# A change to a kernel

A Trainium2 kernel in raw Bass. Each change is traced through the code before it is run; then its result is given, and at the end why.

## The inputs

From the reference program:

~~~python
kernel_name = 'mk_cond_resid_d4_seqx_r8_0f8b9c'
~~~

The reference program's inputs, by name, type and shape:

~~~text
x: float32 [8, 128, 512]
itok_B_0_23: int32 [8]
itok_B_0_15: int32 [8]
itok_B_3_7: int32 [8]
itok_Bx16_0_63: int32 [8, 16]
itok_B_207_1644: int32 [8]
L0_cond_W: float32 [512, 512]
L0_cond_b: float32 [512]
L0_cond_lora_As: float32 [32, 512, 16]
L0_cond_lora_Bs: float32 [32, 16, 512]
L1_cond_weight: float32 [16, 512, 512]
L2_cond_A: float32 [8, 512, 16]
L2_cond_B: float32 [8, 16, 512]
L3_cond_Wq: float32 [4096, 512]
L3_cond_Wk: float32 [1024, 512]
L3_cond_Wv: float32 [1024, 512]
L3_cond_Wo: float32 [512, 4096]
L3_cond_q_norm_w: float32 [128]
L3_cond_k_norm_w: float32 [128]
L3_cond_k_cache: float32 [64, 32, 8, 128]
L3_cond_v_cache: float32 [64, 32, 8, 128]
~~~

## The kernel

This version passes the check below. Parts that the changes do not touch are left out, as marked.

~~~python
from contextlib import ExitStack
import numpy as np
import concourse.bass as bass
from concourse import mybir
ALU = mybir.AluOpType
ACT = mybir.ActivationFunctionType
F32 = mybir.dt.float32
F32R = mybir.dt.float32r
I32 = mybir.dt.int32
P = 128
B = 8
HID = 512
KT = HID // P
RANK = 16
SLOTS0, SLOTS1, SLOTS2 = 32, 16, 8
HQ, HK, D = 32, 8, 128
GROUP = HQ // HK
PAGES, PSIZE, NPP = 64, 32, 16
CACHE = NPP * PSIZE
CCH = CACHE // P
CH = CCH + 1
KEYS = CACHE + P
ROWS_PER_PAGE = PSIZE // CCH
UNITS = HK * B
WQKV = GROUP * D + 2 * D
WCOLS = KT * WQKV + GROUP * HID
WCH = WCOLS // B
AHEAD = B + 1
BLOCK = 32
NB = P // BLOCK
# ... lines 31 to 34 left out
NEG = -1e30
# ... lines 36 to 41 left out
def build(nc, x, x_t, ids0, ids1, ids2, table, lens, w0_t, bias0, lora_a, lora_b, w1_t, w2_b, w2_a,
          w_qkvo, q_norm, k_norm, k_rows, v_rows, inv_freq, row_in_table, ident_in, out):
    ctx = ExitStack()
    with ctx:
        def sem(name):
            return ctx.enter_context(nc.semaphore(name))
        def sb(name, shape, dt=F32, scope=ctx):
            return scope.enter_context(nc.sbuf_tensor(name, shape, dt))
        def pb(name, shape, scope=ctx):
# ... lines 51 to 53 left out
        w_raw = sb("w_raw", [P, 2, WCH])
# ... lines 55 to 59 left out
        ident = sb("ident", [P, P])
        pos = sb("pos", [P, CACHE])
        len_f = sb("len_f", [P, B])
        row_id = sb("row_id", [P, UNITS], I32)
        neg_half = sb("neg_half", [P, GROUP + 1])
        x_s = sb("x_s", [P, 2, HID], F32R)
        k_raw = sb("k_raw", [P, CCH * D])
# ... lines 67 to 70 left out
        w_raw_in = sem("w_raw_in")
        w_split = sem("w_split")
        w_rounded = sem("w_rounded")
        x_s_in, k_in, v_in = sem("x_s_in"), sem("k_in"), sem("v_in")
        k_row_set, v_row_set, row_id_set = sem("k_row_set"), sem("v_row_set"), sem("row_id_set")
        tables_in = sem("tables_in")
        def w_home(chunk):
# ... lines 78 to 83 stand in the diff
            hi = w_hi_flat[:, bass.ds(w_home(chunk), WCH)]
            lo = w_lo_flat[:, bass.ds(w_home(chunk), WCH)]
            return nc.gpsimd.tensor_tensor(lo, raw, hi.bitcast(F32), ALU.subtract)
        with ExitStack() as p1:
# ... lines 88 to 150 left out
            tab8_set, pool_step, arg_set, trig_done, tables_set = (
                psem(s) for s in ("tab8_set", "pool_step", "arg_set", "trig_done", "tables_set"))
            w_first_in = [psem(f"w_first_in_{which}") for which in ("even", "odd")]
# ... lines 154 to 159 stand in the diff
            key_sum = sb("key_sum", [P, D], scope=p2)
            junk = sb("junk", [P, GROUP + 1, D], scope=p2)
            sq = sb("sq", [P, GROUP + 1], scope=p2)
            var = sb("var", [P, GROUP + 1], scope=p2)
            rstd = sb("rstd", [P, GROUP + 1], scope=p2)
            q_gain = sb("q_gain", [P, GROUP], scope=p2)
            kt_hi = sb("kt_hi", [P, 2 * KEYS], F32R, scope=p2)
            kt_lo = sb("kt_lo", [P, 2 * KEYS], F32R, scope=p2)
            qt_hi = sb("qt_hi", [P, GROUP * P], F32R, scope=p2)
            qt_lo = sb("qt_lo", [P, GROUP * P], F32R, scope=p2)
            v_next = sb("v_next", [P, 2 * D], scope=p2)
# ... lines 171 to 180 stand in the diff
            ps_s = pb("ps_s", [P, 3 * 512], p2)
            ps_x = pb("ps_x", [P, 512], p2)
            ps_o0 = pb("ps_o0", [P, 512], p2)
            ps_q = pb("ps_q", [P, 512], p2)
            ps_kv = pb("ps_kv", [P, 512], p2)
            ps_o1 = pb("ps_o1", [P, 512], p2)
            ps_o = (ps_o0, ps_o1)
            def psem(name):
                return ctx.enter_context(nc.semaphore(name))
            mask_set = psem("mask_set")
# ... lines 191 to 196 left out
            kc_turned, kc_hi_out, kc_lo_out = psem("kc_turned"), psem("kc_hi_out"), psem("kc_lo_out")
            vn_out, vn_moved = psem("vn_out"), psem("vn_moved")
            scores, low_done, exp_done, inv_done, prob_done = (psem(s) for s in ("scores", "low_done", "exp_done", "inv_done", "prob_done"))
            blocks_turned = psem("blocks_turned")
            pt_in = [psem(f"pt_in_{j}") for j in range(NB)]
            pv_done, ot_hi_out, ot_lo_out = psem("pv_done"), psem("ot_hi_out"), psem("ot_lo_out")
            out_proj, y_added, out_in = psem("out_proj"), psem("y_added"), psem("out_in")
            MIDDLE = KEYS - (512 - P)
            CUTS = ((KEYS - MIDDLE, KEYS), (0, KEYS - MIDDLE)), ((0, MIDDLE), (MIDDLE, KEYS))
# ... lines 206 to 211 stand in the diff
                return P + (h % 2) * KEYS
            with nc.Block() as block:
                @block.sync
                def _(sp):
                    def first_input(i, s, first=False):
                        e, at = 2 * i + s, slot(s)
                        if not first:
                            sp.wait_ge(l0_done, e - 1)
                            sp.nop(nofuse=True)
                        if not first:
                            sp.dma_start(xbt[:, at, :], one(x_t, e)).then_inc(xt_in[at], 16)
                        id0 = sp.value_load(ids[0:1, 0, bass.ds(e, 1)], min_val=0, max_val=SLOTS0 - 1)
                        sp.dma_start(a0[:, at, :, :], one(lora_a, id0)).then_inc(ab0_in[at], 16)
                        sp.dma_start(b0[0:RANK, at, :], one(lora_b, id0)).then_inc(ab0_in[at], 16)
                        if not first:
                            sp.wait_ge(x1_out, e - 1)
                            sp.nop(nofuse=True)
                        sp.dma_start(xb[:, at, :], one(x, e)).then_inc(x_in[at], 16)
                    def second_weights(i, s, first=False):
                        e, at = 2 * i + s, slot(s)
                        if not first:
                            sp.wait_ge(l1_done, e - 1)
                            sp.nop(nofuse=True)
# ... lines 235 to 254 left out
                    sp.dma_start(ident[:, :], ident_in).then_inc(ident_in_place, 16)
# ... lines 256 to 266 left out
                    with sp.Fori(1, B // 2 - 1) as i:
# ... lines 268 to 271 left out
                    sp.wait_ge(xt_stored, 16)
                    sp.dma_start(x_s[:, :, :].bitcast(F32), xt_dram[0:1, :, :, :].rearrange("a p s c -> p (a s) c")).then_inc(x_s_in, 16)
                    def next_input(u):
# ... lines 275 to 290 stand in the diff
                        sp.dma_start(out[bass.ds(u & 7, 1), :, :].rearrange("a p c -> p (a c)"),
                                     y[:, bass.ds(u & 7, 1), :].rearrange("p a c -> p (a c)")).then_inc(out_in, 16)
                    def step(n, inputs, weights, finished, first=False):
# ... lines 294 to 312 stand in the diff
                    step(UNITS - 2, False, False, True)
                    step(UNITS - 1, False, False, True)
                    store_out(UNITS - 2)
                    store_out(UNITS - 1)
                    sp.wait_ge(out_in, 16 * B)
                @block.gpsimd
                def _(pool):
                    steps = [0]
                    def step(ins):
                        steps[0] += 1
                        ins.then_inc(pool_step, 1)
                        pool.wait_ge(pool_step, steps[0])
                    nc.gpsimd.iota(pos[:, :], [[1, CCH], [CCH, P]], base=0, channel_multiplier=0,
# ... lines 326 to 333 left out
                    step(nc.gpsimd.iota(row_f[:, :], [[0, B]], base=0, channel_multiplier=1,
# ... lines 335 to 354 left out
                    nc.gpsimd.tensor_scalar(wk_signed[:, D // 2:], wk_row[:, D // 2:], -1.0, None, ALU.mult).then_inc(arg_set, 1)
                    pool.wait_ge(row_id_set, 1)
                    for row, row_set, raw, rows, arrived in ((k_row, k_row_set, k_raw, k_rows, k_in), (v_row, v_row_set, v_raw, v_rows, v_in)):
                        nc.gpsimd.tensor_copy(row[:, :], row_id[:, 0:1]).then_inc(row_set, 1)
                        pool.wait_ge(row_set, 1)
                        nc.gpsimd.indirect_dma_start(
                            raw[:, :], None, rows, bass.IndirectOffsetOnAxis(row[:, 0:1], axis=0)).then_inc(arrived, 16)
                    def load_chunk(j, at):
                        pool.dma_start(w_raw[:, at, :], one(w_qkvo, 2 * j + at)).then_inc(w_first_in[at], 16)
                    def split_chunk(j, at):
# ... lines 365 to 367 left out
                        weight_high(nc.gpsimd.tensor_copy, c, w_raw[:, at, :]).then_inc(w_rounded, 1)
                        pool.wait_ge(w_rounded, c + 1)
                        weight_low(c, w_raw[:, at, :]).then_inc(w_split, 1)
                    load_chunk(0, 0)
                    load_chunk(0, 1)
                    with pool.Fori(0, (AHEAD - 1) // 2 - 1) as j:
                        for at in (0, 1):
                            split_chunk(j, at)
                            pool.wait_ge(w_split, 2 * j + at + 1)
# ... lines 377 to 379 left out
                    pool.wait_ge(w_split, AHEAD - 2)
# ... lines 381 to 383 left out
                    def gather(u, row, row_set, raw, rows, arrived):
                        pool.wait_ge(arrived, 16 * u)
                        pool.nop(nofuse=True)
                        nc.gpsimd.tensor_copy(row[:, :], row_id[:, bass.ds(u, 1)]).then_inc(row_set, 1)
                        pool.wait_ge(row_set, u + 1)
                        pool.nop(nofuse=True)
                        nc.gpsimd.indirect_dma_start(
                            raw[:, :], None, rows, bass.IndirectOffsetOnAxis(row[:, 0:1], axis=0)).then_inc(arrived, 16)
                    def next_keys(u):
                        pool.wait_ge(kc_turned, u)
                        gather(u, k_row, k_row_set, k_raw, k_rows, k_in)
                    def next_values(u):
                        pool.wait_ge(pv_done, 2 * u)
                        gather(u, v_row, v_row_set, v_raw, v_rows, v_in)
                    def sum_queries(u, first=False):
# ... lines 399 to 401 left out
                        nc.gpsimd.tensor_tensor(rot[:, 0:GROUP, :], rot_a[:, 0:GROUP, :], rot_b[:, 0:GROUP, :], ALU.add).then_inc(q_summed, 1)
# ... lines 403 to 405 left out
                    def move_new_value(u, values):
                        pool.wait_ge(vn_out, u + 1)
                        if values:
# ... lines 409 to 436 stand in the diff
                        return nc.scalar.activation(dst, src, ACT.Copy)
                    act.dma_start(ids[:, 0, :], ids0).then_inc(ids_in, 16)
                    def input_high(i, s, first=False):
# ... lines 440 to 442 left out
                        copy(xbt_hi[:, :], xbt[:, slot(s), :]).then_inc(xt_hi_out, 1)
# ... lines 444 to 448 left out
                    def first_turned(e, first=False):
# ... lines 450 to 452 left out
                        copy(x1t[:, :], ps_t1[:, :]).then_inc(t1_out, 1)
                    def second_turned(e, first=False):
# ... lines 455 to 457 left out
                        copy(x2t[:, :], ps_t2[:, :]).then_inc(t2_out, 1)
                    def second_low_rank(e, first=False):
# ... lines 460 to 462 left out
                        copy(h2[:, :], ps_h2[0:RANK, 0:P]).then_inc(h2_out, 1)
                    def third_turned(e, first=False):
# ... lines 465 to 467 left out
                        copy(x3t[:, 0, :], ps_t3[:, :]).then_inc(t3_hi, 1)
# ... lines 469 to 488 left out
                    for k in range(KT):
                        act.wait_ge(w0_in[k], 16)
                        copy(w0_hi[:, k, :], w0_raw[:, k, :]).then_inc(w0_hi_out, 1)
# ... lines 492 to 503 left out
                    nc.scalar.activation(exp_warm[:, :], ident[:, 0:1], ACT.Exp)
                    def copy(dst, src):
                        return nc.scalar.activation(dst, src, ACT.Copy)
# ... lines 507 to 515 left out
                        act.wait_ge(kv_proj, u + 1)
                        square(ps_kv[:, 0:D], GROUP)
                    def scale_key(u):
# ... lines 519 to 529 stand in the diff
                        copy(keys_of(kt_hi, u, CACHE, KEYS), ps_kv[:, 2 * D:3 * D]).then_inc(qt_hi_out, 1)
                    def out_high(u, pair, first=False):
                        act.wait_ge(pv_done, 2 * u + pair + 1)
                        if not first:
                            act.wait_ge(out_proj, u)
                        copy(ot_hi[:, pair * PAIR:(pair + 1) * PAIR], ps_o[pair][:, 0:PAIR]).then_inc(ot_hi_out, 1)
                    def new_value(u, first=False):
                        if not first:
                            act.wait_ge(vn_moved, u - 1)
                        copy(next_value(u), ps_kv[:, D:2 * D]).then_inc(vn_out, 1)
                    def exps(n, h):
                        act.wait_ge(low_done, GROUP * n + h + 1)
                        nc.scalar.activation(prob[:, h, :], prob[:, h, :], ACT.Exp, bias=low[:, h:h + 1], scale=-1.0,
                                             accum_out=total[:, h:h + 1]).then_inc(exp_done, 1)
# ... lines 544 to 550 stand in the diff
                        normalize(n, 1)
# ... lines 552 to 587 stand in the diff
                def _(pe):
                    def turn(dst, src, done):
                        for k in range(KT):
                            mm = nc.tensor.transpose(dst[:, k * P:(k + 1) * P], src[:, k * P:(k + 1) * P], ident[:, :])
                        mm.then_inc(done, 1)
# ... lines 593 to 597 left out
                    def base(e, first=False):
                        pe.wait_ge(xt_lo_out, e + 1)
                        for k in range(KT):
# ... lines 601 to 603 left out
                            mm = three(ps_l0[:, :], (xbt_hi[:, cut], xbt_lo[:, cut]), (w0_hi[:, k, :], w0_lo[:, k, :]), k == 0, False)
                        mm.then_inc(base_done, 1)
                    def lora_in(i, s):
                        at = slot(s)
                        pe.wait_ge(ab0_in[at], 32 * turns_of_slot(i, s))
                        for k in range(KT):
                            mm = nc.tensor.matmul(ps_h0[0:RANK, 0:P], a0[:, at, k, :], xbt[:, at, k * P:(k + 1) * P],
                                                  start=(k == 0), stop=(k == KT - 1))
                        mm.then_inc(h0_done, 1)
# ... lines 613 to 615 left out
                    def layer_1(i, s):
# ... lines 617 to 619 left out
                        for k in range(KT):
                            mm = nc.tensor.matmul(ps_l1[:, :], x1t[:, k * P:(k + 1) * P], w1[:, at, k, :],
                                                  start=(k == 0), stop=(k == KT - 1))
                        mm.then_inc(l1_done, 1)
                    def layer_2_in(i, s):
# ... lines 625 to 627 left out
                        for k in range(KT):
                            mm = nc.tensor.matmul(ps_h2[0:RANK, 0:P], b2[:, at, k, :], x2t[:, k * P:(k + 1) * P],
                                                  start=(k == 0), stop=(k == KT - 1))
                        mm.then_inc(h2_done, 1)
# ... lines 632 to 667 left out
                    with pe.Fori(1, B // 2 - 1) as i:
# ... lines 669 to 672 left out
                    def weight_rows(unit, at, size):
                        home = ((unit >> 3) & 1) * WCOLS + at
                        return w_hi_flat[:, bass.ds(home, size)], w_lo_flat[:, bass.ds(home, size)]
                    def project(dst, u, at, size, products=range(3 * KT)):
                        for i in products:
                            k = i // 3
                            w, w_rest = weight_rows(u, k * WQKV + at, size)
                            mm = nc.tensor.matmul(dst, x_s[:, int(i % 3 == 2), k * P:(k + 1) * P], w_rest if i % 3 == 1 else w,
                                                  start=i == 0, stop=i == 3 * KT - 1)
                        return mm
                    def project_queries(u, first=False):
                        pe.wait_ge(x_s_in, 16 * (u + 1))
                        if not first:
                            pe.wait_ge(w_split, ((u >> 3) << 3) + B)
                            pe.wait_ge(qt_lo_out, u)
                        project(ps_q[:, :], u, 0, GROUP * D).then_inc(q_proj, 1)
                    def project_new_key(u, first=False):
# ... lines 690 to 701 stand in the diff
                        pe.wait_ge(key_scaled, u + 1)
                        for h in range(GROUP):
                            nc.tensor.transpose(ps_q[:, h * P:(h + 1) * P], rot[:, h, :], ident[:, :])
                        nc.tensor.transpose(ps_kv[:, 2 * D:3 * D], rot[:, GROUP, :], ident[:, :]).then_inc(rot_turned, 1)
                    def score_pair(n, pair):
                        pe.wait_ge(low_done, GROUP * n + 2 * pair)
                        heads = 2 * pair, 2 * pair + 1
                        def part(h, piece):
                            lo, hi = CUTS[h % 2][piece]
                            q = qt_hi[:, h * P:(h + 1) * P], qt_lo[:, h * P:(h + 1) * P]
                            return three(ps_s[:, score_slot(h) + lo:score_slot(h) + hi], q,
                                         (keys_of(kt_hi, n, lo, hi), keys_of(kt_lo, n, lo, hi)), True, True)
                        for h in heads:
# ... lines 715 to 721 stand in the diff
                            pe.wait_ge(pt_in[j], 16 * NB * (u + 1))
# ... lines 723 to 775 stand in the diff
                    def rest(dst, src, high):
                        return nc.vector.tensor_tensor(dst, src, high.bitcast(F32), ALU.subtract)
                    def input_low(i, s):
                        dve.wait_ge(xt_hi_out, 2 * i + s + 1)
                        rest(xbt_lo[:, :], xbt[:, slot(s), :], xbt_hi[:, :]).then_inc(xt_lo_out, 1)
                    def third_turned(e):
                        dve.wait_ge(t3_hi, e + 1)
                        rest(x3t[:, 1, :], ps_t3[:, :], x3t[:, 0, :]).then_inc(t3_lo, 1)
                    def first_sum(i, s):
                        dve.wait_ge(l0_done, 2 * i + s + 1)
                        dve.wait_ge(x_in[slot(s)], 16 * turns_of_slot(i, s))
                        nc.vector.tensor_tensor(x1[:, slot(s), :], ps_l0[:, :], xb[:, slot(s), :], ALU.add).then_inc(x1_out, 1)
                    def second_sum(e, at):
                        dve.wait_ge(l1_done, e + 1)
                        nc.vector.tensor_tensor(x2[:, at, :], ps_l1[:, :], x1[:, at, :], ALU.add).then_inc(x2_out, 1)
                    def third_sum(e, at, first=False):
# ... lines 792 to 794 left out
                        nc.vector.tensor_tensor(x3[:, :], ps_l2[:, :], x2[:, at, :], ALU.add).then_inc(x3_out, 1)
                    def keep_sum(e):
                        dve.wait_ge(x3_out, e + 1)
                        nc.vector.tensor_copy(y[:, bass.ds(e, 1), :].rearrange("p a c -> p (a c)"), x3[:, :]).then_inc(y_out, 1)
                    def rotary_tables(w, signed, cs, sn):
                        half = D // 2
                        def wide(w, cut):
                            return w[:, cut].rearrange("p (b d) -> p b d", b=1).broadcast_to([P, B, half])
                        for here, there in ((slice(0, half), slice(half, D)), (slice(half, D), slice(0, half))):
                            nc.vector.tensor_tensor(cs[:, :, here], cos_t[:, :, :], wide(w, here), ALU.mult)
                            ins = nc.vector.tensor_tensor(sn[:, :, here], sin_t[:, :, :], wide(signed, there), ALU.mult)
# ... lines 806 to 824 left out
                    for k in range(KT):
                        dve.wait_ge(w0_hi_out, k + 1)
                        rest(w0_lo[:, k, :], w0_raw[:, k, :], w0_hi[:, k, :]).then_inc(w0_lo_out, 1)
# ... lines 828 to 830 left out
                    nc.vector.tensor_scalar(tab8[:, :], tab_i[:, :], float(ROWS_PER_PAGE), None, ALU.mult).then_inc(tab8_set, 1)
                    dve.wait_ge(tab8_set, 1)
                    nc.vector.tensor_tensor(
                        row_id[:, :].rearrange("p (g b) -> p g b", g=HK), part_row[:, :].rearrange("p (g b) -> p g b", g=HK),
                        tab8[:, :].rearrange("p (g b) -> p g b", g=1).broadcast_to([P, HK, B]), ALU.add).then_inc(row_id_set, 1)
                    layers(0, 0, l2=False)
                    layers(0, 1, second=True)
                    with dve.Fori(1, B // 2 - 1) as i:
                        layers(i, 0)
                        layers(i, 1)
                    layers(B // 2 - 1, 0, input_next=False)
                    dve.wait_ge(trig_done, 1)
                    rotary_tables(wq_row, wq_signed, cos_q, sin_q)
# ... lines 844 to 852 stand in the diff
                        for o in (0, D // 2):
                            yield slice(o, o + D // 2), slice(D // 2 - o, D - o), table[:, bass.ds(u & 7, 1), o:o + D // 2].broadcast_to([P, heads, D // 2])
                    def rotate_queries(u, first=False):
# ... lines 856 to 859 left out
                        nc.vector.tensor_tensor(rot_a[:, 0:GROUP, :], q, cos_q[:, bass.ds(u & 7, 1), :].broadcast_to([P, GROUP, D]), ALU.mult)
                    def rotate_queries_rest(u):
                        q = ps_q[:, :].rearrange("p (h d) -> p h d", h=GROUP)
                        for here, there, sines in halves(u, sin_q, GROUP):
                            ins = nc.vector.tensor_tensor(rot_b[:, 0:GROUP, here], q[:, :, there], sines, ALU.mult)
                        ins.then_inc(q_rotated, 1)
                    def variances(u, first=False):
# ... lines 867 to 870 left out
                        nc.vector.tensor_scalar(var[:, :], sq[:, :], 1.0 / D, EPS, ALU.mult, ALU.add).then_inc(var_done, 1)
                    def rotate_key(u, first=False):
# ... lines 873 to 875 left out
                        nc.vector.tensor_tensor(rot_a[:, GROUP:, :], key, cos_k[:, bass.ds(u & 7, 1), :], ALU.mult)
                        for here, there, sines in halves(u, sin_k, 1):
                            ins = nc.vector.tensor_tensor(rot_b[:, GROUP:, here], key[:, :, there], sines, ALU.mult)
                        ins.then_inc(key_rotated, 1)
                        dve.wait_ge(key_rotated, u + 1)
                        nc.vector.tensor_tensor(key_sum[:, :], rot_a[:, GROUP, :], rot_b[:, GROUP, :], ALU.add).then_inc(key_summed, 1)
                    def gains(u, first=False):
                        dve.wait_ge(rstd_done, u + 1)
# ... lines 884 to 893 stand in the diff
                        rest(keys_of(kt_lo, u, CACHE, KEYS), ps_kv[:, 2 * D:3 * D], keys_of(kt_hi, u, CACHE, KEYS)).then_inc(qt_lo_out, 1)
                    def out_low(u, pair):
                        dve.wait_ge(ot_hi_out, 2 * u + pair + 1)
                        half = slice(pair * PAIR, (pair + 1) * PAIR)
                        rest(ot_lo[:, half], ps_o[pair][:, 0:PAIR], ot_hi[:, half]).then_inc(ot_lo_out, 1)
                    def lowest(n, h):
                        dve.wait_ge(scores, GROUP * n + h + 1)
                        dve.nop(nofuse=True)
                        nc.vector.tensor_tensor_reduce(
                            out=prob[:, h, :], in0=ps_s[:, score_slot(h):score_slot(h) + KEYS], in1=mask[:, :], scale=q_gain[:, h:h + 1], scalar=3.0e38,
                            op0=ALU.add, op1=ALU.min, accum_out=low[:, h:h + 1]).then_inc(low_done, 1)
# ... lines 905 to 907 left out
                    def add_out(u):
                        dve.wait_ge(out_proj, u + 1)
                        yb = y[:, bass.ds(u & 7, 1), :].rearrange("p a c -> p (a c)")
                        nc.vector.tensor_tensor(yb, ps_x[:, :], yb, ALU.add).then_inc(y_added, 1)
                    def turn_blocks(n, h, first=False):
                        dve.wait_ge(prob_done, GROUP * n + h + 1)
                        if h == 0 and not first:
                            for j in range(NB):
# ... lines 916 to 960 stand in the diff
                    rotary_tables(wk_row, wk_signed, cos_k, sin_k)
                    variances(0, first=True)
                    dve.wait_ge(tables_set, 2)
                    rotate_key(0, first=True)
# ... lines 965 to 984 stand in the diff
                    add_out(UNITS - 1)
def kernel(x, itok_B_0_23, itok_B_0_15, itok_B_3_7, itok_Bx16_0_63, itok_B_207_1644, L0_cond_W, L0_cond_b,
# ... lines 987 to 1001 left out
    w_qkvo = np.concatenate([qkv, wo], axis=2).reshape(HK, P, B, WCH).transpose(0, 2, 1, 3).reshape(UNITS, P, WCH)
# ... lines 1003 to 1043 left out
~~~

## The check

Each version is built for the chip and then run in the instruction-level simulator with its race detector on. The run must end, and the outputs must be finite and agree with the reference within bounds. A version can fail by a data race, a semaphore race, a deadlock, NaN or inf, wrong values, a read of memory that it has not written, or a refusal by the build. The simulator fills memory that was never written with NaN and refuses most reads of bytes that still belong to an earlier tile.

## Change 1, to the kernel above

~~~diff
--- before.py
+++ after.py
@@ -78,6 +78,8 @@
             return ((chunk >> 3) & 1) * WCOLS + (chunk & 7) * WCH
         w_hi_flat = w_hi[:, :, :].rearrange("p s c -> p (s c)")
         w_lo_flat = w_lo[:, :, :].rearrange("p s c -> p (s c)")
+        def raw_weights(chunk):
+            return w_raw[:, bass.ds(chunk & 1, 1), :].rearrange("p a c -> p (a c)")
         def weight_high(copy, chunk, raw):
             return copy(w_hi_flat[:, bass.ds(w_home(chunk), WCH)], raw)
         def weight_low(chunk, raw):
@@ -154,6 +156,7 @@
             def one(t, at):
                 return t[bass.ds(at, 1)].rearrange("a p k r -> p (a k) r") if len(t.shape) == 4 else t[bass.ds(at, 1)].rearrange("a p c -> (a p) c")
         with ExitStack() as p2:
+            mask = sb("mask", [P, KEYS], scope=p2)
             rot_a = sb("rot_a", [P, GROUP + 1, D], scope=p2)
             rot_b = sb("rot_b", [P, GROUP + 1, D], scope=p2)
             rot = sb("rot", [P, GROUP + 1, D], scope=p2)
@@ -171,10 +174,9 @@
             v_new = sb("v_new", [P, D], scope=p2)
             prob = sb("prob", [P, GROUP, KEYS], scope=p2)
             blocks = sb("blocks", [P, NB, CH, GROUP, BLOCK], scope=p2)
-            prob_t = sb("prob_t", [P, NB, CH, GROUP, BLOCK], scope=p2)
+            prob_t = sb("prob_t", [P, 2 * NB * CH * GROUP * BLOCK], scope=p2)
             ot_hi = sb("ot_hi", [P, GROUP * P], F32R, scope=p2)
             ot_lo = sb("ot_lo", [P, GROUP * P], F32R, scope=p2)
-            mask = sb("mask", [P, KEYS], scope=p2)
             low = sb("low", [P, GROUP], scope=p2)
             total = sb("total", [P, GROUP], scope=p2)
             inv = sb("inv", [P, GROUP], scope=p2)
@@ -206,6 +208,13 @@
             def keys_of(kt, u, lo, hi):
                 return kt[:, bass.ds((u & 1) * KEYS + lo, hi - lo)]
             PAIR = 2 * P
+            RUN = CH * GROUP * BLOCK
+            def place_block(issuer, n, a, j):
+                issuer.dma_start(prob_t[j * BLOCK:(j + 1) * BLOCK, bass.ds((n & 1) * NB * RUN + a * RUN, RUN)],
+                                 blocks[a * BLOCK:(a + 1) * BLOCK, j, :, :, :].rearrange("p c h q -> p (c h q)")).then_inc(pt_in[j], 16)
+            def turned_probs(u, c, pair):
+                half = prob_t[:, bass.ds((u & 1) * NB * RUN, NB * RUN)]
+                return half.rearrange("p (a c h q) -> p h a c q", a=NB, c=CH, h=GROUP)[:, 2 * pair:2 * pair + 2, :, c, :]
             def next_value(u):
                 return v_next[:, bass.ds((u & 1) * D, D)]
             def score_slot(h):
@@ -275,16 +284,20 @@
                         sp.wait_ge(kv_proj, u)
                         sp.nop(nofuse=True)
                         sp.dma_start(x_s[:, :, :].bitcast(F32), xt_dram[bass.ds(u & 7, 1), :, :, :].rearrange("a p s c -> p (a s) c")).then_inc(x_s_in, 16)
+                    def next_weights(n):
+                        sp.wait_ge(w_split, n + AHEAD - 1)
+                        sp.nop(nofuse=True)
+                        sp.dma_start(w_raw[:, bass.ds((n + AHEAD) & 1, 1), :].rearrange("p a c -> p (a c)"),
+                                     w_qkvo[bass.ds(n + AHEAD, 1), :, :].rearrange("a p c -> p (a c)")).then_inc(w_raw_in, 16)
                     def place_blocks(n, first=False):
                         sp.wait_ge(blocks_turned, GROUP * (n + 1))
                         sp.nop(nofuse=True)
                         if not first:
-                            sp.wait_ge(pv_done, 2 * n)
-                        sp.nop(nofuse=True)
-                        for a in range(NB):
+                            sp.wait_ge(pv_done, 2 * (n - 1))
+                            sp.nop(nofuse=True)
+                        for a in range(NB - 1):
                             for j in range(NB):
-                                sp.dma_start(prob_t[j * BLOCK:(j + 1) * BLOCK, a, :, :, :].rearrange("p c h q -> p (c h q)"),
-                                             blocks[a * BLOCK:(a + 1) * BLOCK, j, :, :, :].rearrange("p c h q -> p (c h q)")).then_inc(pt_in[j], 16)
+                                place_block(sp, n, a, j)
                     def store_out(u):
                         sp.wait_ge(y_added, u + 1)
                         sp.nop(nofuse=True)
@@ -294,19 +307,19 @@
                         if inputs:
                             next_input(n + 2)
                         if weights:
-                            sp.wait_ge(w_split, n + AHEAD)
-                            sp.nop(nofuse=True)
-                            sp.dma_start(w_raw[:, 0, :], w_qkvo[bass.ds(n + AHEAD, 1), :, :].rearrange("a p c -> p (a c)")).then_inc(w_raw_in, 16)
+                            next_weights(n + 1)
                         place_blocks(n, first)
                         if finished:
                             store_out(n - 2)
                     sp.wait_ge(xt_stored, 32)
                     next_input(1)
+                    next_weights(0)
                     sp.wait_ge(xt_stored, 16 * B)
                     step(0, True, True, False, first=True)
-                    with sp.Fori(1, UNITS - AHEAD) as n:
+                    step(1, True, True, False, first=True)
+                    with sp.Fori(2, UNITS - AHEAD - 1) as n:
                         step(n, True, True, False)
-                    with sp.Fori(UNITS - AHEAD, UNITS - B + 2) as n:
+                    with sp.Fori(UNITS - AHEAD - 1, UNITS - B + 2) as n:
                         step(n, True, False, False)
                     with sp.Fori(UNITS - B + 2, UNITS - 2) as n:
                         step(n, True, False, True)
@@ -409,28 +422,42 @@
                             pool.wait_ge(pv_done, 2 * u)
                         pool.nop(nofuse=True)
                         nc.gpsimd.tensor_copy(v_new[:, :], next_value(u)).then_inc(vn_moved, 1)
-                    def step(n, weights, keys, values, last):
+                    def set_mask(u, first=False):
+                        if not first:
+                            pool.wait_ge(low_done, GROUP * u)
+                            pool.nop(nofuse=True)
+                        nc.gpsimd.tensor_scalar(mask[:, 0:CACHE], pos[:, :], len_f[:, bass.ds(u & 7, 1)], NEG,
+                                                ALU.is_ge, ALU.mult).then_inc(mask_set, 1)
+                    def step(n, weights, keys, last, first=False, second=False):
+                        if not first:
+                            move_new_value(n - 1, not second)
+                            if not second:
+                                next_values(n - 1)
                         if weights:
                             pool.wait_ge(w_rounded, n + AHEAD + 1)
-                            weight_low(n + AHEAD, w_raw[:, 0, :]).then_inc(w_split, 1)
+                            weight_low(n + AHEAD, raw_weights(n + AHEAD)).then_inc(w_split, 1)
                         if not last:
                             sum_queries(n + 1)
                             norm_factors(n + 1)
                         if keys:
                             next_keys(n + 2)
-                        move_new_value(n, values)
-                        if values:
-                            next_values(n)
+                        if not last:
+                            set_mask(n + 1)
                     sum_queries(0, first=True)
                     norm_factors(0)
                     next_keys(1)
-                    step(0, True, True, False, False)
-                    with pool.Fori(1, UNITS - AHEAD) as n:
-                        step(n, True, True, True, False)
+                    nc.gpsimd.memset(mask[:, CACHE:], 0.0)
+                    set_mask(0, first=True)
+                    step(0, True, True, False, first=True)
+                    step(1, True, True, False, second=True)
+                    with pool.Fori(2, UNITS - AHEAD) as n:
+                        step(n, True, True, False)
                     with pool.Fori(UNITS - AHEAD, UNITS - 2) as n:
-                        step(n, False, True, True, False)
-                    step(UNITS - 2, False, False, True, False)
-                    step(UNITS - 1, False, False, True, True)
+                        step(n, False, True, False)
+                    step(UNITS - 2, False, False, False)
+                    step(UNITS - 1, False, False, True)
+                    move_new_value(UNITS - 1, True)
+                    next_values(UNITS - 1)
                 @block.scalar
                 def _(act):
                     def copy(dst, src):
@@ -519,11 +546,11 @@
                         act.wait_ge(key_summed, u + 1)
                         act.wait_ge(rstd_done, u + 1)
                         nc.scalar.activation(rot[:, GROUP, :], key_sum[:, :], ACT.Copy, scale=rstd[:, GROUP:GROUP + 1]).then_inc(key_scaled, 1)
-                    def cached_high(u, first=False):
+                    def cached_high(u, bank, first=False):
                         act.wait_ge(kc_turned, u + 1)
                         if not first:
                             act.wait_ge(scores, GROUP * (u - 1))
-                        copy(keys_of(kt_hi, u, 0, CACHE), ps_x[:, :]).then_inc(kc_hi_out, 1)
+                        copy(keys_of(kt_hi, u, 0, CACHE), bank[:, :]).then_inc(kc_hi_out, 1)
                     def rotated_high(u):
                         act.wait_ge(rot_turned, u + 1)
                         copy(qt_hi[:, :], ps_q[:, :])
@@ -544,7 +571,15 @@
                     def normalize(n, h):
                         act.wait_ge(inv_done, GROUP * n + h + 1)
                         nc.scalar.activation(prob[:, h, :], prob[:, h, :], ACT.Copy, scale=inv[:, h:h + 1]).then_inc(prob_done, 1)
-                    def step(n, last, first=False, second=False):
+                    def place_blocks(n, first=False):
+                        act.wait_ge(blocks_turned, GROUP * (n + 1))
+                        if not first:
+                            act.wait_ge(pv_done, 2 * (n - 1))
+                        for j in range(NB):
+                            place_block(act, n, NB - 1, j)
+                    def step(n, last, head=True, out=True, first=False):
+                        if head:
+                            out_high(n - 2, 1, first=first)
                         exps(n, 0)
                         exps(n, 1)
                         normalize(n, 0)
@@ -552,36 +587,37 @@
                         if not last:
                             query_squares(n + 1, range(GROUP))
                             key_squares(n + 1)
-                            new_value(n + 1, first=first)
-                            cached_high(n + 1, first=first)
+                            new_value(n + 1, first=not out)
                         exps(n, 2)
-                        if not first:
-                            out_high(n - 1, 0, first=second)
                         exps(n, 3)
+                        normalize(n, 2)
                         if not last:
                             scale_key(n + 1)
-                        normalize(n, 2)
-                        if not first:
-                            out_high(n - 1, 1, first=second)
+                            cached_high(n + 1, ps_o1, first=not out)
+                        normalize(n, 3)
                         if not last:
                             rotated_high(n + 1)
-                        normalize(n, 3)
+                        if out:
+                            out_high(n - 1, 0, first=not head)
+                        place_blocks(n, first=not head)
                     store(B - 2)
                     second_turned(B - 1)
                     query_squares(0, range(GROUP), first=True)
                     key_squares(0)
                     new_value(0, first=True)
                     second_low_rank(B - 1)
-                    cached_high(0, first=True)
+                    cached_high(0, ps_x, first=True)
                     scale_key(0)
                     rotated_high(0)
                     third_turned(B - 1)
                     store(B - 1)
-                    step(0, False, first=True)
-                    step(1, False, second=True)
-                    with act.Fori(2, UNITS - 1) as n:
+                    step(0, False, head=False, out=False)
+                    step(1, False, head=False)
+                    step(2, False, first=True)
+                    with act.Fori(3, UNITS - 1) as n:
                         step(n, False)
                     step(UNITS - 1, True)
+                    out_high(UNITS - 2, 1)
                     out_high(UNITS - 1, 0)
                     out_high(UNITS - 1, 1)
                 @block.tensor
@@ -690,12 +726,12 @@
                         if not first:
                             pe.wait_ge(vn_out, u)
                         project(ps_kv[:, 0:2 * D], u, GROUP * D, 2 * D).then_inc(kv_proj, 1)
-                    def turn_cached(u, added=None):
-                        if added is not None:
-                            pe.wait_ge(y_added, added)
+                    def turn_cached(u, bank, evicted=None):
+                        if evicted is not None:
+                            pe.wait_ge(ot_lo_out, evicted)
                         pe.wait_ge(k_in, 16 * (u + 1))
                         for c in range(CCH):
-                            mm = nc.tensor.transpose(ps_x[:, c * P:(c + 1) * P], k_raw[:, c * D:(c + 1) * D], ident[:, :])
+                            mm = nc.tensor.transpose(bank[:, c * P:(c + 1) * P], k_raw[:, c * D:(c + 1) * D], ident[:, :])
                         mm.then_inc(kc_turned, 1)
                     def turn_rotated(u):
                         pe.wait_ge(q_summed, u + 1)
@@ -715,7 +751,7 @@
                             part(h, 0)
                         for h in heads:
                             part(h, 1).then_inc(scores, 1)
-                    def values(u, first=False):
+                    def values(u, cached, first=False):
                         pe.wait_ge(v_in, 16 * (u + 1))
                         pe.wait_ge(vn_moved, u + 1)
                         for j in range(NB):
@@ -723,53 +759,57 @@
                         if not first:
                             pe.wait_ge(ot_lo_out, 2 * u)
                         for pair in (0, 1):
+                            if pair == 1:
+                                pe.wait_ge(kc_lo_out, cached)
                             for c in range(CH):
                                 v = v_raw[:, c * D:(c + 1) * D] if c < CCH else v_new[:, :]
-                                mm = nc.tensor.matmul(ps_o[pair][:, 0:PAIR], v,
-                                                      prob_t[:, :, c, 2 * pair:2 * pair + 2, :].rearrange("p a h q -> p h a q"),
+                                mm = nc.tensor.matmul(ps_o[pair][:, 0:PAIR], v, turned_probs(u, c, pair),
                                                       start=c == 0, stop=c == CH - 1)
                             mm.then_inc(pv_done, 1)
-                    def put_out(u):
+                    def put_out(u, first=False):
+                        if not first:
+                            pe.wait_ge(y_added, u)
+                        pe.wait_ge(ot_lo_out, 2 * u + 2)
                         for h in range(GROUP):
-                            if h % 2 == 0:
-                                pe.wait_ge(ot_lo_out, 2 * u + h // 2 + 1)
                             ot = ot_hi[:, h * P:(h + 1) * P], ot_lo[:, h * P:(h + 1) * P]
                             mm = three(ps_x[:, :], ot, weight_rows(u, KT * WQKV + h * HID, HID), h == 0, h == GROUP - 1)
                         mm.then_inc(out_proj, 1)
-                    def step(n, last, first=False, second=False, wait_added=True):
+                    def step(n, last, out=True, pv=True, first=False):
                         pe.wait_ge(qt_lo_out, n + 1)
                         pe.wait_ge(kc_lo_out, n + 1)
                         score_pair(n, 0)
                         if not last:
                             project_queries(n + 1)
+                        score_pair(n, 1)
+                        if not last:
                             project_new_key(n + 1)
-                            turn_cached(n + 1, n - 1 if wait_added else None)
-                        score_pair(n, 1)
-                        if not first:
-                            values(n - 1, first=second)
+                            turn_cached(n + 1, ps_o1, 2 * (n - 1) if out else None)
+                        if out:
+                            put_out(n - 2, first=first)
                         if not last:
                             turn_rotated(n + 1)
-                        if not first:
-                            pe.wait_ge(kc_lo_out, n + 1 if last else n + 2)
-                            put_out(n - 1)
+                        if pv:
+                            values(n - 1, n + 1 if last else n + 2, first=not out)
                     pe.wait_ge(w_split, B)
                     project_queries(0, first=True)
                     project_new_key(0, first=True)
                     pe.wait_ge(x2_out, B)
                     turn(ps_t2, x2[:, slot(B - 1), :], t2_done)
-                    turn_cached(0)
+                    turn_cached(0, ps_x)
                     layer_2_in(B // 2 - 1, 1)
                     layer_2_out(B - 1, slot(B - 1))
                     turn_rotated(0)
                     pe.wait_ge(x3_out, B)
                     pe.wait_ge(t3_lo, B - 1)
                     turn(ps_t3, x3, t3_done)
-                    step(0, False, first=True, wait_added=False)
-                    step(1, False, second=True, wait_added=False)
-                    with pe.Fori(2, UNITS - 1) as n:
+                    step(0, False, out=False, pv=False)
+                    step(1, False, out=False)
+                    step(2, False, first=True)
+                    with pe.Fori(3, UNITS - 1) as n:
                         step(n, False)
                     step(UNITS - 1, True)
-                    values(UNITS - 1)
+                    put_out(UNITS - 2)
+                    values(UNITS - 1, UNITS)
                     put_out(UNITS - 1)
                 @block.vector
                 def _(dve):
@@ -844,9 +884,6 @@
                     layers(B // 2 - 1, 1, l0=False, input_next=False)
                     def rest(dst, src, high):
                         return nc.vector.tensor_tensor(dst, src, high.bitcast(F32), ALU.subtract)
-                    def set_mask(u):
-                        nc.vector.tensor_scalar(mask[:, 0:CACHE], pos[:, :], len_f[:, bass.ds(u & 7, 1)], NEG,
-                                                ALU.is_ge, ALU.mult).then_inc(mask_set, 1)
                     def swap(src, heads):
                         return src.rearrange("p (h s d) -> p h s d", h=heads, s=2)
                     def halves(u, table, heads):
@@ -884,10 +921,10 @@
                         nc.vector.tensor_scalar(q_gain[:, :], rstd[:, 0:GROUP], -SCALE, None, ALU.mult).then_inc(gain_done, 1)
                     def weights_high(n):
                         dve.wait_ge(w_raw_in, 16 * (n + 1))
-                        weight_high(nc.vector.tensor_copy, n + AHEAD, w_raw[:, 0, :]).then_inc(w_rounded, 1)
-                    def cached_low(u):
+                        weight_high(nc.vector.tensor_copy, n + AHEAD, raw_weights(n + AHEAD)).then_inc(w_rounded, 1)
+                    def cached_low(u, bank):
                         dve.wait_ge(kc_hi_out, u + 1)
-                        rest(keys_of(kt_lo, u, 0, CACHE), ps_x[:, :], keys_of(kt_hi, u, 0, CACHE)).then_inc(kc_lo_out, 1)
+                        rest(keys_of(kt_lo, u, 0, CACHE), bank[:, :], keys_of(kt_hi, u, 0, CACHE)).then_inc(kc_lo_out, 1)
                     def rotated_low(u):
                         dve.wait_ge(qt_hi_out, u + 1)
                         rest(qt_lo[:, :], ps_q[:, :], qt_hi[:, :])
@@ -916,45 +953,42 @@
                                 dve.wait_ge(pt_in[j], 16 * NB * n)
                         nc.vector.transpose(blocks[:, :, :, h, :].rearrange("p j c q -> p c j q"),
                                             prob[:, h, :].rearrange("p (c j k) -> p c j k", c=CH, j=NB)).then_inc(blocks_turned, 1)
-                    def step(n, weights, last, add=True, first=False):
-                        if add:
-                            add_out(n - 2)
-                        if weights:
-                            weights_high(n)
+                    def step(n, weights, last, head=True, out=True, first=False):
+                        if head:
+                            out_low(n - 2, 1)
                         dve.wait_ge(mask_set, n + 1)
                         dve.wait_ge(gain_done, n + 1)
                         if not first:
                             dve.wait_ge(blocks_turned, GROUP * n)
                         lowest(n, 0)
                         lowest(n, 1)
+                        if weights:
+                            weights_high(n)
                         inverse(n, 0)
                         inverse(n, 1)
                         if not last:
                             rotate_queries(n + 1)
                             rotate_queries_rest(n + 1)
+                        lowest(n, 2)
+                        lowest(n, 3)
                         turn_blocks(n, 0, first)
-                        turn_blocks(n, 1)
                         if not last:
                             variances(n + 1)
                             rotate_key(n + 1)
-                        lowest(n, 2)
-                        lowest(n, 3)
-                        if not last:
-                            cached_low(n + 1)
-                        if not first:
-                            out_low(n - 1, 0)
+                        turn_blocks(n, 1)
                         inverse(n, 2)
                         inverse(n, 3)
-                        if not first:
-                            out_low(n - 1, 1)
+                        if head:
+                            add_out(n - 2)
                         turn_blocks(n, 2)
                         if not last:
                             rotated_low(n + 1)
                             gains(n + 1)
                         turn_blocks(n, 3)
                         if not last:
-                            dve.wait_ge(low_done, GROUP * (n + 1))
-                            set_mask(n + 1)
+                            cached_low(n + 1, ps_o1)
+                        if out:
+                            out_low(n - 1, 0)
                     dve.wait_ge(tables_set, 1)
                     rotate_queries(0, first=True)
                     rotate_queries_rest(0)
@@ -965,20 +999,19 @@
                     dve.wait_ge(x2_out, B)
                     third_sum(B - 1, slot(B - 1))
                     gains(0)
-                    cached_low(0)
+                    cached_low(0, ps_x)
                     rotated_low(0)
                     keep_sum(B - 1)
                     third_turned(B - 1)
                     dve.wait_ge(y_out, B)
-                    nc.vector.memset(mask[:, CACHE:], 0.0)
-                    set_mask(0)
-                    step(0, True, False, add=False, first=True)
-                    step(1, True, False, add=False)
+                    step(0, True, False, head=False, out=False, first=True)
+                    step(1, True, False, head=False)
                     with dve.Fori(2, UNITS - AHEAD) as n:
                         step(n, True, False)
                     with dve.Fori(UNITS - AHEAD, UNITS - 1) as n:
                         step(n, False, False)
                     step(UNITS - 1, False, True)
+                    out_low(UNITS - 2, 1)
                     add_out(UNITS - 2)
                     out_low(UNITS - 1, 0)
                     out_low(UNITS - 1, 1)
~~~

### Trace

1. The diff, hunk by hunk.
- `raw_weights(chunk)`: a view of `w_raw` slot `chunk & 1`.
- `mask` moves to the head of the p2 scope; `prob_t` doubles to 2·4·5·4·32·4 = 20480 bytes per partition.
- `place_block` and `turned_probs` pick the half of `prob_t` by `n & 1`.
- SP: `next_weights(n)` loads chunk n+9 into slot `(n+9)&1`; one call comes before the steps, then step n calls `next_weights(n + 1)`. `place_blocks` sends three of four `a` rows and waits `pv_done` 2(n-1).
- Pool: takes `set_mask` and the memset of the mask tail; moves the new value one step later.
- ACT: `cached_high` with a bank; sends the fourth `a` row; `out_high` reordered.
- PE: `turn_cached` into `ps_o1`; `put_out(n-2)`; `values(n-1)` with a `kc_lo_out` wait before pair 1.
- DVE: `weights_high` after `lowest(n, 1)`; `cached_low` from `ps_o1`; `out_low`/`add_out` reordered.

2. Slots of `w_raw`. AHEAD = 9, so chunks 0 to 8 are loaded first, chunk 7 in slot 1 and chunk 8 in slot 0. `next_weights(0)` loads chunk 9 into slot 1 after `w_split` ≥ 8, which means chunk 7 is split. `next_weights(1)` loads chunk 10 into slot 0 after `w_split` ≥ 9, so chunk 8 is split. In the middle, n = 20: chunk 29 into slot 1 after `w_split` ≥ 28, chunk 27 being split. The last call is `next_weights(54)`, from step 53 (`Fori(2, 54)`), chunk 63; DVE's last `weights_high` is n = 54. The bytes are safe and the counts agree.

3. The semaphore of the same loads. Both calls end in `.then_inc(w_raw_in, 16)`, and DVE waits `w_raw_in, 16 * (n + 1)`. Can load n+1 be issued while load n is still in flight? `next_weights(n+1)` waits `w_split` ≥ n+9, which proves chunks up to n+8. Chunk n+9, the one load n brings, is not among them. Before the change, load n waited `w_split` ≥ n+9, so chunk n+8 had been loaded, rounded and split, and only one load was ever pending.

4. Whether another chain closes step 3. In SP step n, `next_input(n + 2)` waits `kv_proj` ≥ n+2, from `project_new_key(n+1)` in PE step n. That sits after `score_pair(n, 1)`, which waits `low_done` ≥ 4n+2, i.e. `lowest(n, 1)`. On DVE `weights_high(n)` comes directly after `lowest(n, 1)`, so the chain reaches back to just before the wait on load n. `project_new_key(n+1)` also waits `vn_out` n+1, an ACT copy from the step before. `project_queries(n+1)` waits `w_split` ≥ ((n+1)>>3)·8 + 8, for n = 0 only 8, for n = 7 only 16, which is chunk 15 and below n+9. `qt_lo_out` n+1 and `kc_lo_out` n+1 come from DVE step n-1, after `weights_high(n-1)`. For n = 0, nothing printed demands `w_raw_in` = 16 before load 1 goes out. SP itself never waits on `w_raw_in`.

5. What that means. Loads 0 and 1 run on the SP queue together, both raising `w_raw_in`. The Trainium skill's DMA page says a DMA's 16 increments come from engines that finish independently, that completion is not FIFO per issuing engine, and that two DMAs in flight on one semaphore can let an early wait pass on the later one's increments. So DVE's wait for 16 can be met by increments of load 1 while part of chunk 9 is missing. The kernel's prologue uses `w_first_in_even` and `w_first_in_odd` for its two slots; here there is one semaphore for two.

6. `pt_in[j]`, now raised from SP and ACT: twelve DMAs and four. Can generation n overlap generation n-1? `turn_blocks(n, 0)` waits `pt_in[j]` ≥ 64n for each j, and both issuers wait `blocks_turned` ≥ 4(n+1), so generation n-1 has landed. Totals are 4 rows × 16 = 64 per j per unit, matching `16 * NB * (u + 1)`. `prob_t` half n&1 was last read by `values(n-2)`, `pv_done` 2(n-1). Closed.

7. `ps_o1` shared. `turn_cached(n+1, ps_o1, 2(n-1))` follows `out_low(n-2, 1)`, whose count is 2(n-2)+2 = 2(n-1). `values(n-1)` pair 1 waits `kc_lo_out` n+2, from `cached_low(n+1)`. For step 0 and 1 nothing earlier occupies the bank from unit values. Closed, subject to the phase-1 aliasing in the left-out lines.

8. Cycle over heads: `out_high(n-2, 1)` on ACT needs `pv_done` 2(n-1), from PE step n-1, whose pair 1 needs `cached_low(n)` at the end of DVE step n-1, which precedes `out_low(n-2, 1)` in step n. `out_high(n-1, 0)` at ACT's end needs PE's pair 0 of step n, which needs `vn_moved` n from Pool step n and the blocks of unit n-1. No cycle appears. `add_out(n-2)` follows `put_out(n-2)`.

9. Mask on Pool: SBUF operands only. `set_mask(n+1)` waits `low_done` 4(n+1), all four reads of unit n; DVE waits `mask_set` n+1. The memset of the tail precedes `set_mask(0)`, on Pool. Weight ring: chunk 20 first touches the output columns (3072 on) of units 0–7, at n = 11; `put_out(7)` runs in step 9 and `add_out(7)` in DVE step 9 precedes it.

10. Left-out lines hide the phase-1 layout, so the shift of p2 tensors by 2560 bytes and the growth of `prob_t` stay unjudged. The fault of steps 3 to 5 is on the printed lines: two loads in flight on `w_raw_in` with a wait that either may satisfy, from the first unit on. The forecast is a semaphore race at `weights_high`; the partial read of `w_raw` it allows is its consequence.

Verdict before the run: it fails with a semaphore race (chance of passing: 14 in 100).

### Result

The version failed with a semaphore race.

~~~text
SemaphoreRace: SP (I-443) increments semaphore 100:w_raw_in from 16 to 32 and is not ordered after DVE (I-3101)'s wait for it >= 16, which can be met by SP (I-436) (incremented it to 16) and also by this update: on hardware the wait may pass after either.
~~~

## Trying a fix

Steps 3 to 5 already found this. SP (I-436) is `next_weights(0)`, which takes `w_raw_in` to 16; SP (I-443) is `next_weights(1)`, which takes it to 32; DVE (I-3101) is the wait in `weights_high(0)`. Load n must complete before load n+1 is issued, while both slots stay.

~~~diff
--- before.py
+++ after.py
@@ -286,4 +286,6 @@
                         sp.dma_start(x_s[:, :, :].bitcast(F32), xt_dram[bass.ds(u & 7, 1), :, :, :].rearrange("a p s c -> p (a s) c")).then_inc(x_s_in, 16)
                     def next_weights(n):
+                        sp.wait_ge(w_raw_in, 16 * n)
+                        sp.nop(nofuse=True)
                         sp.wait_ge(w_split, n + AHEAD - 1)
                         sp.nop(nofuse=True)
~~~

Load n now goes out only after `w_raw_in` holds 16n, so its increments come after all those that `weights_high(n-1)` counts. Calls run 0 to 54 without a gap, so the counts match, and the wait needs only loads already issued, so it adds no cycle. The early load and both slots remain. The main risk is a fault hidden so far: Pool's first writes to the moved `mask`, or the doubled `prob_t`, over the left-out phase-1 layout. Chance of passing: 75 in 100.

The patched version passed the check.

The run confirms that `sp.wait_ge(w_raw_in, 16 * n)` removes the race and uncovers no other; the patched version was not run on a chip. The patch cures the fault and keeps both slots and the early issue, but gives up two loads in flight. "Load n must complete before load n+1 is issued" is too strong: a semaphore per slot, as `w_first_in` has, would also serve. The forecast's risk over left-out layout was a guess.

## Why change 1 failed

The Trainium skill's page on DMA gives the rule: engines finish independently, so two DMAs in flight on one semaphore can fill a count before the first has landed. Before the change, a load waited for the split of the chunk brought by the load before it, which follows DVE's wait on that load. A chip could round chunk 9 from a partly loaded slot, so harm is possible there.

The trace in hindsight. Steps 3 to 5 decided it, and they hold. Step 10 rightly leaves the phase-1 layout open; the patched version keeps the larger `prob_t`, the moved `mask` and Pool's writes to it, so that doubt is settled for the simulator.

To carry over. When a load gains a second buffer so that two DMAs may be in flight and the consumer waits for the first alone, check that a wait before the second issue proves that the first has landed or that the consumer's wait on it was passed, or that each slot has its own semaphore.
